# A change to a kernel

A Trainium2 kernel in Tile for eight cores. Each change is traced through the code before it is run; then its result is given, and at the end why.

## The inputs

From the reference program:

~~~python
kernel_name = 'mk_prb_d1_jaxref_r8_7cb9b8'
~~~

The reference program's inputs, by name, type and shape, before any split over the cores:

~~~text
L0_attn_x: bfloat16 [32, 256, 128]
L0_attn_nm_w1: bfloat16 [128, 128]
L0_attn_nm_b1: bfloat16 [128]
L0_attn_nm_w2: bfloat16 [128, 128]
L0_attn_nm_b2: bfloat16 [128]
L0_attn_q_w: bfloat16 [128, 128]
L0_attn_q_b: bfloat16 [128]
L0_attn_k_w: bfloat16 [128, 128]
L0_attn_k_b: bfloat16 [128]
L0_attn_v_w: bfloat16 [128, 128]
L0_attn_v_b: bfloat16 [128]
L0_ffn_gate_w: bfloat16 [16, 128]
L0_ffn_expert_bias: bfloat16 [16]
L0_ffn_w_gate: bfloat16 [16, 128, 128]
L0_ffn_w_up: bfloat16 [16, 128, 128]
L0_ffn_w_down: bfloat16 [16, 128, 128]
L0_ffn_shared_gate_w: bfloat16 [128, 128]
L0_ffn_shared_up_w: bfloat16 [128, 128]
L0_ffn_shared_down_w: bfloat16 [128, 128]
~~~

## The kernel

This version passes the check below.

~~~python
import concourse.bass as bass
import concourse.tile as tile
from concourse import mybir
from concourse.libnrt import PhysicalAddress
from concourse.replica_groups import get_dma_mask_from_physical, logical_to_physical_core_id
F32 = mybir.dt.float32
BF = mybir.dt.bfloat16
ALU = mybir.AluOpType
ACT = mybir.ActivationFunctionType
AX = mybir.AxisListType
ENG = mybir.EngineType
P = 128
D = 128
NE = 16
NT = 8
NC = 2
CT = 4
CH = 512
NEG = -1.0e30
EPS = 1e-5
ROUTE = 2.826
def input_shard_spec():
    return {"L0_attn_x": (("core_a", "core_b", "hbm"), None, None)}
def _full(t):
    return t[tuple(slice(None) for _ in t.shape)]
def _route(arm, src_rank, dst_rank):
    base = arm.logical - arm.logical % 8
    node = arm.pa.node_id
    src = logical_to_physical_core_id(base + src_rank, node)
    dst = logical_to_physical_core_id(base + dst_rank, node)
    pa = PhysicalAddress.from_phys(dst, node)
    return pa, get_dma_mask_from_physical(src, dst)
def kernel(tc: tile.TileContext, ins: dict, outs: list) -> None:
    nc = tc.nc
    out = outs[0]
    A = lambda n: _full(ins["L0_attn_" + n])
    Fn = lambda n: _full(ins["L0_ffn_" + n])
    from contextlib import ExitStack
    with ExitStack() as es:
        cst = es.enter_context(tc.tile_pool(name="cst", bufs=1))
        wk = es.enter_context(tc.tile_pool(name="wk", bufs=3))
        dr = es.enter_context(tc.tile_pool(name="dr", bufs=1, space=bass.MemoryType.DRAM))
        ps = es.enter_context(tc.tile_pool(name="ps", bufs=1, space=bass.MemoryType.PSUM))
        es.enter_context(tc.manual_schedule())
        def bank(tag, dt=F32, n=512, p=P):
            return ps.tile([p, n], dt, name="b" + tag, tag=tag, bufs=2)
        x_sb = cst.tile([P, NT, D], BF, name="x_sb")
        xd = A("x").flatten_outer_dims().rearrange("(t p) d -> p t d", t=NT)
        aw = cst.tile([P, 5, D], BF, name="aw")
        w1, w2, qw, kw, vw = [aw[:, i, :] for i in range(5)]
        gw_n = cst.tile([NE, D], BF, name="gw_n")
        brow = cst.tile([3, D], BF, name="brow")
        vrow = cst.tile([1, D + NE], BF, name="vrow")
        warm = cst.tile([1, 1], F32, name="warm")
        nc.vector.memset(warm[:], 1.0)
        nc.scalar.activation(out=warm[:], in_=warm[:], func=ACT.Sqrt)
        shw = cst.tile([P, 3, D], BF, name="shw")
        names = [("shared_gate_w", "w_gate"), ("shared_up_w", "w_up"), ("shared_down_w", "w_down")]
        wt = [cst.tile([P, NE, D], BF, name=f"wt{k}") for k in range(3)]
        def wdma(k, q):
            src = Fn(names[k][1])[8 * q:8 * q + 8].rearrange("e i d -> (e i) d")
            dst = wt[k][:, 8 * q:8 + 8 * q, :].rearrange("p e i -> p (e i)").unsqueeze(1)
            nc.sync.dma_start_transpose(out=dst, in_=src)
        for t in (0, 2):
            nc.sync.dma_start(out=x_sb[:, t:t + 2, :], in_=xd[:, t:t + 2, :])
        nc.sync.dma_start(out=x_sb[:, 4:8, :], in_=xd[:, 4:8, :])
        nc.scalar.dma_start(out=qw, in_=A("q_w")[:, :])
        nc.scalar.dma_start(out=kw, in_=A("k_w")[:, :])
        nc.scalar.dma_start(out=vw, in_=A("v_w")[:, :])
        nc.scalar.dma_start(out=vrow[:, 0:D], in_=A("v_b").unsqueeze(0))
        nc.sync.dma_start(out=w1, in_=A("nm_w1")[:, :])
        for k in range(2):
            nc.sync.dma_start(out=shw[:, k, :], in_=Fn(names[k][0])[:, :])
        wdma(0, 0)
        wdma(1, 0)
        nc.sync.dma_start(out=shw[:, 2, :], in_=Fn(names[2][0])[:, :])
        wdma(2, 0)
        xm = cst.tile([P, CT, 2 * D], BF, name="xm")
        nc.sync.dma_start(out=xm[:], in_=A("x").flatten_outer_dims().rearrange("(b p j) d -> p b (j d)", b=CT, j=2))
        for k in range(3):
            wdma(k, 1)
        idf = cst.tile([P, P], F32, name="idf")
        nc.vector.memset(idf[:], 0.0)
        mhalf = cst.tile([P, CT], F32, name="mhalf")
        nc.gpsimd.memset(mhalf[:], -0.5)
        eps_t = cst.tile([P, 1], F32, name="eps_t")
        nc.gpsimd.memset(eps_t[:], EPS)
        wz = cst.tile([P, CH], BF, name="wz")
        nc.vector.memset(wz[:], 0.0)
        ones = cst.tile([1, P], BF, name="ones")
        nc.gpsimd.memset(ones[:], 1.0)
        nc.gpsimd.affine_select(out=idf[:], in_=idf[:], compare_op=ALU.not_equal, fill=1.0,
                                base=0, pattern=[[-1, P]], channel_multiplier=1)
        idb = cst.tile([P, P], BF, name="idb")
        nc.vector.tensor_copy(out=idb[:], in_=idf[:])
        nc.gpsimd.dma_start(out=w2, in_=A("nm_w2")[:, :])
        for i, n in enumerate(["nm_b1", "nm_b2", "q_b"]):
            nc.gpsimd.dma_start(out=brow[i:i + 1, :], in_=A(n).unsqueeze(0))
        nc.gpsimd.dma_start(out=gw_n[:], in_=Fn("gate_w")[:, :])
        nc.gpsimd.dma_start(out=vrow[:, D:D + NE], in_=Fn("expert_bias").unsqueeze(0))
        KW = 160
        masks = []
        for s in range(2):
            mk = cst.tile([P, KW], F32, name=f"mask{s}")
            nc.gpsimd.memset(mk[:], 0.0)
            masks.append(mk)
        KS = 352
        pz = cst.tile([P, 3 * 512 + 2 * KS], BF, name="pz")
        pz5 = pz[:, 0:4 * 512].rearrange("p (b k) -> p b k", b=4)
        nc.vector.memset(pz5[:, :, KW:KS], 0.0)
        def pzt(t):
            return pz[:, t * 256:(t + 1) * 256]
        wb = bank("y")
        def spin(k, n=CH):
            for _ in range(k):
                nc.tensor.matmul(wb[:, 0:n], lhsT=wz[:, 0:P], rhs=wz[:, 0:n], start=True, stop=True, skip_group_check=True)
        xh = cst.tile([P, NC, CH], BF, name="xh")
        xl = cst.tile([P, NC, CH], BF, name="xl")
        xb = cst.tile([P, CT, 2 * D], F32, name="xb")
        ebias = cst.tile([P, NE], F32, name="ebias")
        ct_dr = dr.tile([NC, NE, CH], BF, name="ct_dr")
        cb = [cst.tile([P, NE, CH], BF, name=f"cb{c}") for c in range(NC)]
        scale = 1.0 / float(D) ** 0.5
        S = [dict() for _ in range(NC)]
        def tl(c, shape, dt, name):
            t = cst.tile(shape, dt, name=f"{name}{c}")
            S[c][name] = t
            return t
        wts = cst.tile([P, 3, D], BF, name="wts")
        st = cst.tile([P, NT, 6], F32, name="st")
        mv = cst.tile([P, NT, 2], F32, name="mv")
        sd = cst.tile([P, NT], F32, name="sd")
        rs = cst.tile([P, NT], F32, name="rs")
        xn = cst.tile([P, NT, D], F32, name="xn")
        def stats(t0, t1):
            for t in range(t0, t1):
                nc.vector.bn_stats(out=st[:, t, :], in_=x_sb[:, t, :])
                if t > t0:
                    nc.vector.bn_aggr(out=mv[:, t - 1, :], in_=st[:, t - 1, :])
            nc.vector.bn_aggr(out=mv[:, t1 - 1, :], in_=st[:, t1 - 1, :])
        nm = cst.tile([P, NT], F32, name="nm")
        def xnorm_pool(t):
            nc.gpsimd.tensor_scalar(out=xn[:, t, :], in0=x_sb[:, t, :], scalar1=nm[:, t:t + 1],
                                    scalar2=rs[:, t:t + 1], op0=ALU.add, op1=ALU.mult)
        def xnorm(t, eng):
            eng.tensor_scalar(out=xn[:, t, :], in0=x_sb[:, t, :], scalar1=mv[:, t, 0:1],
                              scalar2=rs[:, t:t + 1], op0=ALU.subtract, op1=ALU.mult)
        def trans(c):
            tp = bank("g")
            for t in range(CT):
                nc.tensor.transpose(tp[:, t * P:(t + 1) * P], xn[:, c * CT + t, :], idf[:])
            nc.scalar.copy(out=xh[:, c, :], in_=tp[:])
            return tp
        def low(c, tp):
            nc.vector.tensor_tensor(out=xl[:, c, :], in0=tp[:], in1=xh[:, c, :], op=ALU.subtract)
        def hid_hi(c):
            hp = bank("p")
            nc.tensor.matmul(hp[:], lhsT=w1, rhs=xh[:, c, :], start=True, stop=False)
            return hp
        def hid_lo(c, hp):
            nc.tensor.matmul(hp[:], lhsT=w1, rhs=xl[:, c, :], start=False, stop=True)
            hT = tl(c, [P, CH], BF, "hT")
            nc.scalar.activation(out=hT[:], in_=hp[:], func=ACT.Relu, bias=bcf[:, 0:1])
        def gate_mm(c, tag):
            gp = bank(tag)
            for t in range(CT):
                sl = slice(t * P, (t + 1) * P)
                o = gp[:, t * NE:(t + 1) * NE]
                nc.tensor.matmul(o, lhsT=xh[:, c, sl], rhs=gwt[:], start=(t == 0), stop=False, skip_group_check=True)
                nc.tensor.matmul(o, lhsT=xl[:, c, sl], rhs=gwt[:], start=False, stop=True, skip_group_check=True)
            sg = tl(c, [P, CT, NE], F32, "sg")
            nc.scalar.activation(out=sg[:].rearrange("p t e -> p (t e)"), in_=gp[:, 0:CT * NE], func=ACT.Tanh, scale=0.5)
        def gate_sel(c):
            sg = S[c]["sg"]
            eng = nc.vector if c == 0 else nc.gpsimd
            eng.tensor_scalar(out=sg[:], in0=sg[:], scalar1=0.5, scalar2=0.5, op0=ALU.mult, op1=ALU.add)
            yield
            sel = tl(c, [P, CT, NE], F32, "sel")
            eng.tensor_tensor(out=sel[:], in0=sg[:], in1=ebias[:].unsqueeze(1).to_broadcast([P, CT, NE]), op=ALU.add)
            yield
            m8 = tl(c, [P, CT, 8], F32, "m8")
            rep = tl(c, [P, CT, NE], F32, "rep")
            for t in range(CT):
                nc.vector.max(out=m8[:, t, :], in_=sel[:, t, :])
            for t in range(CT):
                nc.vector.match_replace(out=rep[:, t, :], in_to_replace=m8[:, t, :], in_values=sel[:, t, :], imm_value=-3.0e38)
            yield
            nc.vector.scalar_tensor_tensor(out=rep[:], in0=rep[:], scalar=-2.9e38, in1=sg[:], op0=ALU.is_lt, op1=ALU.mult)
            yield
            sm = tl(c, [P, CT], F32, "sm")
            nc.vector.tensor_reduce(out=sm[:], in_=rep[:], axis=AX.X, op=ALU.add)
            yield
            nc.vector.reciprocal(out=sm[:], in_=sm[:])
            yield
            cw = tl(c, [P, CT, NE], BF, "cw")
            nc.vector.scalar_tensor_tensor(out=cw[:], in0=rep[:], scalar=ROUTE,
                                           in1=sm[:].unsqueeze(2).to_broadcast([P, CT, NE]), op0=ALU.mult, op1=ALU.mult)
            yield
            tb = bank("y", BF, 1024)
            for t in range(CT):
                nc.tensor.transpose(tb[0:NE, t * P:(t + 1) * P], cw[:, t, :], idb[:])
            if c == 0:
                nc.tensor.transpose(tb[:, 4 * P:5 * P], shw[:, 2, :], idb[:])
            yield
            ctt = tl(c, [NE, CH], BF, "ctt")
            nc.vector.tensor_copy(out=ctt[:], in_=tb[0:NE, 0:CH])
            if c == 0:
                nc.scalar.copy(out=wts[:, 2, :], in_=tb[:, 4 * P:5 * P])
            (nc.gpsimd if c == 0 else nc.sync).dma_start(out=ct_dr[c], in_=ctt[:])
            near = 6 if c == 0 else 0
            for e in range(near):
                nc.sync.dma_start(out=cb[c][:, e, :], in_=ctt[e:e + 1, :].unsqueeze(1).broadcast_to([1, P, CH]))
            for a, b in ((6, 9), (9, 12), (12, 16)) if c == 0 else ((0, 4), (4, 8), (8, 12), (12, 16)):
                nc.sync.dma_start(out=cb[c][:, a:b, :], in_=ct_dr[c][a:b].unsqueeze(0).broadcast_to([P, b - a, CH]))
            yield
        def step(g, n=1):
            for _ in range(n):
                next(g, None)
        def query(c):
            hT = S[c]["hT"]
            qp = bank("p")
            nc.tensor.matmul(qp[:], lhsT=a_hi[:], rhs=hT[:], start=True, stop=False)
            nc.tensor.matmul(qp[:], lhsT=a_lo[:], rhs=hT[:], start=False, stop=True)
            qT = tl(c, [P, CH], BF, "qT")
            nc.scalar.activation(out=qT[:], in_=qp[:], func=ACT.Identity, bias=cq[:])
        def value(c):
            hT = S[c]["hT"]
            vp = bank("p")
            for t in range(CT):
                nc.tensor.matmul(vp[:, t * P:(t + 1) * P], lhsT=hT[:, t * P:(t + 1) * P], rhs=wv[:],
                                 start=(t == 0), stop=True, skip_group_check=True)
            v = S[c]["v"]
            nc.scalar.copy(out=v[:, :, 0:D], in_=vp[:].rearrange("p (t d) -> p t d", t=CT))
        def score_mm(c, b, tag):
            hT, qT = S[c]["hT"], S[c]["qT"]
            sp = bank(tag)
            for s in range(2):
                t = 2 * b + s
                k0 = b * 256 + (96 if s else 0)
                nc.tensor.matmul(sp[:, s * KW:(s + 1) * KW], lhsT=qT[:, t * P:(t + 1) * P], rhs=hT[:, k0:k0 + KW],
                                 start=(s == 0), stop=True, skip_group_check=True)
            return sp
        def score_max(c, b, sp):
            mx, sc = S[c]["mx"], S[c]["sc"]
            for s in range(2):
                t = 2 * b + s
                nc.vector.tensor_tensor_reduce(out=sc[:, t, :], in0=sp[:, s * KW:(s + 1) * KW], in1=masks[s][:], scale=1.0,
                                               scalar=-3.0e38, op0=ALU.add, op1=ALU.max, accum_out=mx[:, t:t + 1])
        def score_sub(c, b):
            ts = slice(2 * b, 2 * b + 2)
            sc = S[c]["sc"][:, ts, :]
            nc.gpsimd.tensor_tensor(out=sc, in0=sc, in1=S[c]["mx"][:, ts].unsqueeze(2).to_broadcast([P, 2, KW]), op=ALU.subtract)
        def soft_exp(c, b):
            o = (2 * c + b) * 512
            dst = pz[:, o:o + 2 * KS].rearrange("p (s k) -> p s k", s=2)[:, :, 0:KW]
            nc.scalar.activation(out=dst, in_=S[c]["sc"][:, 2 * b:2 * b + 2, :], func=ACT.Exp, scale=scale)
        pT = cst.tile([P, 2, NC * CH], BF, name="pT")
        p_dr = dr.tile([NC, CH, 256], BF, name="p_dr")
        def probs_t():
            for c in range(NC):
                nc.sync.dma_start(out=p_dr[c].rearrange("(t p) k -> p t k", t=CT),
                                  in_=pz[:, c * CT * 256:(c + 1) * CT * 256].rearrange("p (t k) -> p t k", t=CT))
            for c in range(NC):
                nc.sync.dma_start_transpose(out=pT[:, :, c * CH:(c + 1) * CH], in_=p_dr[c])
        def attend(c, b):
            pv = bank("p")
            for t in range(2):
                for k in range(2):
                    nc.tensor.matmul(pv[:, t * (D + 1):(t + 1) * (D + 1)], lhsT=pT[:, k, c * CH + b * 256 + t:c * CH + (b + 1) * 256:2], rhs=S[c]["v"][:, 2 * b + k, :],
                                     start=(t == 0 and k == 0), stop=(k == 1), skip_group_check=True)
            rv = cst.tile([P, 2], F32, name=f"rv{c}{b}")
            pw = pv[:, 0:2 * (D + 1)].rearrange("p (t d) -> p t d", t=2)
            nc.vector.reciprocal(out=rv[:], in_=pw[:, :, D])
            for t in range(2):
                o = xb[:, 2 * c + b, t * D:(t + 1) * D]
                nc.vector.scalar_tensor_tensor(out=o, in0=pw[:, t, 0:D], scalar=rv[:, t:t + 1], in1=o, op0=ALU.mult, op1=ALU.add)
        for c in range(NC):
            tl(c, [P, CT], F32, "mx")
            tl(c, [P, CT, KW], F32, "sc")
            v = tl(c, [P, CT, D + 1], BF, "v")
        PIECES = [(0, 0, 4), (1, 0, 2), (1, 2, 2)]
        NP = len(PIECES)
        recv = [cst.tile([P, 8, n * D], BF, name=f"recv{m}") for m, (_, _, n) in enumerate(PIECES)]
        res = [cst.tile([P, n // 2, 2 * D], BF, name=f"res{m}") for m, (_, _, n) in enumerate(PIECES)]
        od = _full(out).flatten_outer_dims().rearrange("(r t) d -> r t d", r=8)
        cc = None
        def open_cc():
            nonlocal cc
            cc = es.enter_context(tc.collective(replica_groups=[list(range(8))], shared_outs=[r_[:] for r_ in recv], sems=NP + 3))
        yc = [None] * NP
        blocks = [(0, [0], (0, 0, 4)), (1, [0], (1, 0, 4))]
        for m, (c, ft, n) in enumerate(PIECES):
            per = CT // n
            for i in range(NE // per):
                ge = list(range(1 + per * i, 1 + per * (i + 1)))
                split = m == NP - 1 and ge[-1] == NE
                blocks += [(m, [e], PIECES[m]) for e in ge] if split else [(m, ge, PIECES[m])]
        NB = len(blocks)
        H = [None] * NB
        XC = [None] * NB
        BOTH = (15, 21, 25, 31, 33)
        POOLED = [b for b in range(13, NB) if b == 13 or b % 2 == 0 or b in BOTH or b >= NB - 4]
        EVAC = [2, 3, 4] + [b for b in range(9, NB) if b != 12 and (b not in POOLED or b in BOTH)]
        def scale_in(b):
            m, ge, (c, ft, n) = blocks[b]
            N, W = n * P, len(ge) * n * P
            tok = slice(ft * P, ft * P + N)
            xc = wk.tile([P, CH], BF, name="xc", bufs=6)
            nc.gpsimd.tensor_tensor(out=xc[:, 0:W].rearrange("p (e t) -> p e t", t=N),
                                    in0=xh[:, c, tok].unsqueeze(1).to_broadcast([P, len(ge), N]),
                                    in1=cb[c][:, ge[0] - 1:ge[-1], tok], op=ALU.mult)
            XC[b] = xc
        UB = [None] * NB
        UP = [None] * NB
        def proj(b, k, o):
            m, ge, (c, ft, n) = blocks[b]
            N = n * P
            tok = slice(ft * P, ft * P + N)
            for i, e in enumerate(ge):
                src = XC[b][:, i * N:(i + 1) * N] if k == 1 and b in POOLED else xh[:, c, tok]
                nc.tensor.matmul(o[:, i * N:(i + 1) * N], lhsT=wt[k][:, e - 1, :] if e else wts[:, k, :], rhs=src,
                                 start=(i == 0), stop=True, skip_group_check=True)
        GP = [None] * NB
        def gate_proj(b):
            GP[b] = bank("g")
            proj(b, 0, GP[b])
        def up_mm(b, tag):
            UP[b] = bank(tag)
            proj(b, 1, UP[b])
        def gu(b, late=False):
            m, ge, (c, ft, n) = blocks[b]
            N, W = n * P, len(ge) * n * P
            tok = slice(ft * P, ft * P + N)
            if GP[b] is None:
                gate_proj(b)
            gp = GP[b]
            if UP[b] is None:
                up_mm(b, "u" if b % 2 == 0 or b < 13 else "p")
            up = UP[b]
            s = wk.tile([P, CH], BF, name="s", bufs=4)
            nc.scalar.activation(out=s[:, 0:W], in_=gp[:, 0:W], func=ACT.Silu)
            UB[b] = (s, up, W)
            if not late:
                uev(b)
        def uev(b):
            s, up, W = UB[b]
            if b in EVAC:
                u_ = wk.tile([P, CH], BF, name="ub", bufs=4)
                nc.scalar.copy(out=u_[:, 0:W], in_=up[:, 0:W])
                UB[b] = (s, u_, W)
        def hm(b, eng=nc.vector):
            s, u_, W = UB[b]
            if b == 1:
                h = cst.tile([P, CH], BF, name="hs")
            else:
                h = wk.tile([P, CH], BF, name="h", bufs=12)
            eng.tensor_tensor(out=h[:, 0:W], in0=s[:, 0:W], in1=u_[:, 0:W], op=ALU.mult)
            H[b] = h
        def resid(b):
            nc.gpsimd.tensor_tensor(out=xb[:, b, :], in0=xm[:, b, :], in1=bv[:], op=ALU.add)
        def combine(b, eng=nc.vector):
            m, ge, (c, ft, n) = blocks[b]
            if ge[0] == 0 or b in POOLED:
                return
            N, W = n * P, len(ge) * n * P
            h2 = wk.tile([P, CH], BF, name="h2", bufs=8)
            eng.tensor_tensor(out=h2[:, 0:W].rearrange("p (e t) -> p e t", t=N), in0=H[b][:, 0:W].rearrange("p (e t) -> p e t", t=N),
                              in1=cb[c][:, ge[0] - 1:ge[-1], ft * P:ft * P + N], op=ALU.mult)
            H[b] = h2
        def y_bank(m):
            if yc[m] is None:
                yc[m] = bank("y")
                return True
            return False
        def down(b):
            m, ge, (c, ft, n) = blocks[b]
            N = n * P
            if b == 1:
                return
            if b > 1 and m > 0 and yc[m] is None:
                y_bank(m)
                for t in range(n):
                    o = ((PIECES[m][1] + t) // 2) * 2 * P + t % 2
                    nc.tensor.matmul(yc[m][:, t * D:(t + 1) * D], lhsT=H[1][:, o:o + 2 * P - 1:2], rhs=wts[:, 2, :],
                                     start=(t == 0), stop=False, skip_group_check=True)
            first = y_bank(m)
            for i, e in enumerate(ge):
                for t in range(n):
                    o = i * N + (t // 2) * 2 * P + t % 2
                    nc.tensor.matmul(yc[m][:, t * D:(t + 1) * D], lhsT=H[b][:, o:o + 2 * P - 1:2], rhs=wt[2][:, e - 1, :] if e else wts[:, 2, :],
                                     start=(first and i == 0 and t == 0), stop=(e == NE), skip_group_check=True)
            if ge[-1] == NE:
                finish(m)
        def finish(m):
            c, ft, n = PIECES[m]
            N = n * P
            nb, b0 = n // 2, (c * CT + ft) // 2
            nc.vector.tensor_tensor(out=res[m][:], in0=yc[m][:, 0:n * D].rearrange("p (b e) -> p b e", b=nb),
                                    in1=xb[:, b0:b0 + nb, :], op=ALU.add)
            base = (c * CT + ft) * P
            groups = [(cc.sems[m], 1, 8)] if m < NP - 1 else [(cc.sems[m + g], r0, r1) for g, (r0, r1) in enumerate([(1, 3), (3, 5), (5, 7), (7, 8)])]
            last = m == NP - 1
            for arm in tc.SwitchCoreId(engines=[ENG.Pool, ENG.SP] + ([ENG.Activation] if last else []), n=128):
                r = arm.logical % 8
                if r == 0:
                    if m == 0:
                        cc.wait_entry_barrier(synchronizes=[r_[:] for r_ in recv])
                    for g, (sem, r0, r1) in enumerate(groups):
                        tot = sum(_route(arm, q, 0)[1].bit_count() for q in range(r0, r1))
                        cc.wait_inc(sem, tot, acquire=[recv[m][:, r0:r1, :]])
                        if g == 0:
                            nc.sync.dma_start(out=od[0, base:base + N].rearrange("(b p j) d -> p b (j d)", p=P, j=2), in_=res[m][:])
                        for b in range(nb):
                            for q0, q1 in ((1, 4), (4, 8)) if m < NP - 1 else ((r0, r1),):
                                (nc.scalar if last and g % 2 else nc.sync).dma_start(out=od[q0:q1, base + b * 256:base + (b + 1) * 256].rearrange("q (p j) d -> p q (j d)", j=2),
                                                  in_=recv[m][:, q0:q1, b * 2 * D:(b + 1) * 2 * D])
                else:
                    pa, mask = _route(arm, r, 0)
                    sem = [sm for sm, r0, r1 in groups if r0 <= r < r1][0]
                    cc.remote_dma(recv[m][:, r, :], res[m][:].rearrange("p b e -> p (b e)"), remote_sem=sem,
                                  pid=pa.pnc, routing_id=pa.rid, dma_engine_mask=mask)
        spin(7)
        t0 = bank("g", BF, 1024)
        nc.tensor.transpose(t0[:, 0:P], w2, idb[:])
        stats(0, 2)
        stats(2, 4)
        nc.gpsimd.tensor_scalar(out=nm[:, 0:CT], in0=mv[:, 0:CT, 0], scalar1=-1.0, scalar2=0.0, op0=ALU.mult, op1=ALU.add)
        nc.scalar.activation(out=sd[:, 0:CT], in_=mv[:, 0:CT, 1], func=ACT.Sqrt, bias=eps_t[:])
        nc.scalar.activation(out=warm[:], in_=warm[:], func=ACT.Silu)
        w2t = cst.tile([P, P], BF, name="w2t")
        nc.vector.tensor_copy(out=w2t[:], in_=t0[:, 0:P])
        spin(1)
        t1 = bank("g")
        nc.tensor.matmul(t1[:, 0:128], lhsT=qw, rhs=w2t[:], start=True, stop=True, skip_group_check=True)
        nc.tensor.matmul(t1[:, 128:256], lhsT=kw, rhs=w2t[:], start=False, stop=True, skip_group_check=True)
        nc.vector.reciprocal(out=rs[:, 0:CT], in_=sd[:, 0:CT])
        xnorm_pool(3)
        for t in (0, 1, 2):
            xnorm(t, nc.vector)
        t9 = bank("p", BF, 1024)
        nc.tensor.transpose(t9[:, 0:3], brow[:], idb[0:3, 0:3])
        nc.tensor.transpose(t9[:, 4:4 + NE], gw_n[:], idb[0:NE, 0:NE])
        bcf = cst.tile([P, 3], F32, name="bcf")
        nc.vector.tensor_copy(out=bcf[:], in_=t9[:, 0:3])
        bcol = cst.tile([P, 3], BF, name="bcol")
        nc.vector.tensor_copy(out=bcol[:], in_=t9[:, 0:3])
        gwt = cst.tile([P, NE], BF, name="gwt")
        nc.vector.tensor_copy(out=gwt[:], in_=t9[:, 4:4 + NE])
        tp0 = trans(0)
        t3 = bank("y")
        nc.tensor.matmul(t3[:, 128:256], lhsT=w2t[:], rhs=vw, start=True, stop=True, skip_group_check=True)
        nc.tensor.matmul(t3[:, 0:1], lhsT=qw, rhs=bcol[:, 1:2], start=False, stop=True, skip_group_check=True)
        t6 = bank("u", BF, 1024)
        for k in range(2):
            nc.tensor.transpose(t6[:, k * P:(k + 1) * P], shw[:, k, :], idb[:])
        b2r = cst.tile([P, P], BF, name="b2r")
        nc.gpsimd.tensor_copy(out=b2r[:], in_=bcol[:, 1:2].to_broadcast([P, P]))
        for s, mk in enumerate(masks):
            off = 32 * s
            nc.gpsimd.affine_select(out=mk[:], in_=mk[:], compare_op=ALU.is_ge, fill=NEG,
                                    base=32 - off, pattern=[[1, KW]], channel_multiplier=-1)
            nc.gpsimd.affine_select(out=mk[:], in_=mk[:], compare_op=ALU.is_ge, fill=NEG,
                                    base=32 + off, pattern=[[-1, KW]], channel_multiplier=1)
        for c in range(NC):
            nc.gpsimd.memset(S[c]["v"][:, :, D:D + 1], 1.0)
        wqk = cst.tile([P, 256], F32, name="wqk")
        nc.scalar.copy(out=wqk[:], in_=t1[:, 0:256])
        stats(4, 6)
        nc.vector.tensor_copy(out=wts[:, 0:2, :].rearrange("p k d -> p (k d)"), in_=t6[:, 0:2 * P])
        spin(1)
        hp0 = hid_hi(0)
        low(0, tp0)
        stats(6, 8)
        bq = cst.tile([P, 1], F32, name="bq")
        nc.vector.tensor_tensor(out=bq[:], in0=t3[:, 0:1], in1=bcf[:, 2:3], op=ALU.add)
        nc.vector.tensor_scalar(out=nm[:, CT:NT], in0=mv[:, CT:NT, 0], scalar1=-1.0, scalar2=None, op0=ALU.mult)
        nc.gpsimd.tensor_scalar(out=rs[:, CT:NT], in0=mv[:, CT:NT, 1], scalar1=EPS, scalar2=None, op0=ALU.add)
        nc.gpsimd.tensor_tensor(out=rs[:, CT:NT], in0=rs[:, CT:NT], in1=mhalf[:], op=ALU.pow)
        xnorm_pool(7)
        xnorm_pool(6)
        gu(0)
        hid_lo(0, hp0)
        gate_mm(0, "y")
        t2 = bank("p")
        nc.tensor.matmul(t2[:, 0:128], lhsT=wqk[:, 0:128], rhs=wqk[:, 128:256], start=True, stop=True, skip_group_check=True)
        nc.tensor.matmul(t2[:, 128:129], lhsT=wqk[:, 128:256], rhs=bq[:], start=False, stop=True, skip_group_check=True)
        gu(2)
        t4 = bank("p")
        nc.tensor.matmul(t4[:, 0:128], lhsT=b2r[:], rhs=vw, start=True, stop=False, skip_group_check=True)
        nc.tensor.matmul(t4[:, 0:128 + NE], lhsT=ones[:], rhs=vrow[:], start=False, stop=True, skip_group_check=True)
        g0, g1 = gate_sel(0), gate_sel(1)
        a_hi = cst.tile([P, P], BF, name="a_hi")
        nc.vector.tensor_copy(out=a_hi[:], in_=t2[:, 0:128])
        a_lo = cst.tile([P, P], BF, name="a_lo")
        nc.vector.tensor_tensor(out=a_lo[:], in0=t2[:, 0:128], in1=a_hi[:], op=ALU.subtract)
        cq = cst.tile([P, 1], F32, name="cq")
        nc.vector.tensor_copy(out=cq[:], in_=t2[:, 128:129])
        nc.vector.tensor_copy(out=ebias[:], in_=t4[:, 128:128 + NE])
        bv = cst.tile([P, 2 * D], F32, name="bv")
        nc.vector.tensor_copy(out=bv[:, 0:D], in_=t4[:, 0:128])
        step(g0, 2)
        for t in (4, 5):
            xnorm(t, nc.vector)
        step(g0, 1)
        hm(0)
        step(g0, 1)
        query(0)
        gu(3, late=True)
        tp1 = trans(1)
        uev(3)
        hm(2, nc.gpsimd)
        hp1 = hid_hi(1)
        low(1, tp1)
        step(g0, 3)
        wv = cst.tile([P, P], BF, name="wv")
        nc.vector.tensor_copy(out=wv[:], in_=t3[:, 128:256])
        gu(1)
        hid_lo(1, hp1)
        sp0 = score_mm(0, 0, "p")
        score_max(0, 0, sp0)
        score_sub(0, 0)
        gate_mm(1, "y")
        gate_proj(4)
        step(g0, 1)
        hm(3)
        gu(4, late=True)
        step(g0, 1)
        hm(1)
        query(1)
        uev(4)
        sp1 = score_mm(0, 1, "p")
        score_max(0, 1, sp1)
        score_sub(0, 1)
        gu(5)
        sp0 = score_mm(1, 0, "p")
        score_max(1, 0, sp0)
        score_sub(1, 0)
        hm(4)
        gu(6)
        sp1 = score_mm(1, 1, "p")
        score_max(1, 1, sp1)
        score_sub(1, 1)
        step(g1, 2)
        hm(5)
        hm(6)
        gate_proj(7)
        gate_proj(8)
        up_mm(7, "u")
        up_mm(8, "u")
        nc.gpsimd.tensor_copy(out=bv[:, D:2 * D], in_=bv[:, 0:D])
        nc.scalar.activation(out=warm[:], in_=warm[:], func=ACT.Exp)
        for c in range(NC):
            for b in range(2):
                soft_exp(c, b)
        probs_t()
        gu(7)
        gu(8)
        down(0)
        combine(2)
        combine(3)
        combine(4, nc.gpsimd)
        combine(6, nc.gpsimd)
        resid(0)
        down(2)
        down(3)
        step(g1, 1)
        combine(5)
        up_mm(9, "p")
        up_mm(10, "p")
        down(5)
        down(4)
        step(g1, 4)
        scale_in(13)
        resid(1)
        gu(9)
        hm(7)
        combine(7)
        down(6)
        gu(10)
        hm(8)
        step(g1, 2)
        combine(8)
        gu(11)
        hm(9)
        extra = {
            12: [lambda: resid(2)],
            16: [lambda: value(0)],
            13: [lambda: resid(3)],
            17: [lambda: open_cc(), lambda: attend(0, 0)],
            18: [lambda: attend(0, 1)],
            20: [lambda: value(1)],
            22: [lambda: attend(1, 0)],
            25: [lambda: attend(1, 1)],
        }
        c_at, d_at, x_at, h_at = {}, {}, {}, {}
        for b in range(NB):
            pooled = b in POOLED
            if b >= 10:
                h_at.setdefault(max(b, 10), []).append(b)
            ct_ = b + (0 if pooled else 1)
            if b < 7:
                continue
            if b > 8:
                c_at.setdefault(max(ct_, 10), []).append(b)
            lag = 4 if b == NB - 5 else 3 if b < NB - 2 else 1
            d_at.setdefault(max(ct_ + lag, max(d_at, default=0)), []).append(b)
            if pooled and b > 13:
                x_at.setdefault(max(b - 4, 10), []).append(b)
        for i in range(10, NB + 6):
            for b in x_at.get(i, []):
                scale_in(b)
            if 11 < i < NB:
                gu(i)
            for f in extra.get(i, []):
                f()
            for b in h_at.get(i, []):
                hm(b)
            for b in c_at.get(i, []):
                combine(b)
            for b in d_at.get(i, []):
                down(b)
~~~

## The check

Each version is built for the chip and then run in the instruction-level simulator with its race detector on. The run must end, and the outputs must be finite and agree with the reference within bounds. A version can fail by a data race, a semaphore race, a deadlock, NaN or inf, wrong values, a read of memory that it has not written, or a refusal by the build. The simulator fills memory that was never written with NaN and refuses most reads of bytes that still belong to an earlier tile. Tile gives a tile its slot at its first write; tiles of one tag take their slots in the order in which the code first writes them, while other ready work may be reordered; a deadlock over slots is found when the kernel is built. The race detector takes semaphore waits and drains, with what follows from them, as order. Queue order serves between TensorE's matmuls and transposes, except in the row-tile case below; on another engine it does not order a compute instruction's write after an earlier compute instruction's read, whatever the distance. It also counts as data races, when nothing orders them, two engines on one PSUM bank and 32-partition quadrant, reads included; two matmuls from different row tiles of one tiling mode into one bank and quadrant; and two Pool instructions in which different Q7 cores both read or both write the same 16 partitions, the cores being counted from each operand's start partition. A wait on an engine's compute instruction covers its earlier compute instructions. Most reads of SBUF or PSUM bytes last written under another tensor's name are refused, padding included.

## Change 1, to the kernel above

~~~diff
--- before.py
+++ after.py
@@ -212,6 +212,8 @@
                 nc.sync.dma_start(out=cb[c][:, e, :], in_=ctt[e:e + 1, :].unsqueeze(1).broadcast_to([1, P, CH]))
             for a, b in ((6, 9), (9, 12), (12, 16)) if c == 0 else ((0, 4), (4, 8), (8, 12), (12, 16)):
                 nc.sync.dma_start(out=cb[c][:, a:b, :], in_=ct_dr[c][a:b].unsqueeze(0).broadcast_to([P, b - a, CH]))
+                if (c, a) == (1, 4):
+                    probs_x()
             yield
         def step(g, n=1):
             for _ in range(n):
@@ -260,6 +262,7 @@
             for c in range(NC):
                 nc.sync.dma_start(out=p_dr[c].rearrange("(t p) k -> p t k", t=CT),
                                   in_=pz[:, c * CT * 256:(c + 1) * CT * 256].rearrange("p (t k) -> p t k", t=CT))
+        def probs_x():
             for c in range(NC):
                 nc.sync.dma_start_transpose(out=pT[:, :, c * CH:(c + 1) * CH], in_=p_dr[c])
         def attend(c, b):
@@ -300,7 +303,7 @@
         XC = [None] * NB
         BOTH = (15, 21, 25, 31, 33)
         POOLED = [b for b in range(13, NB) if b == 13 or b % 2 == 0 or b in BOTH or b >= NB - 4]
-        EVAC = [2, 3, 4] + [b for b in range(9, NB) if b != 12 and (b not in POOLED or b in BOTH)]
+        EVAC = [2, 3] + [b for b in range(9, NB) if b != 12 and (b not in POOLED or b in BOTH)]
         def scale_in(b):
             m, ge, (c, ft, n) = blocks[b]
             N, W = n * P, len(ge) * n * P
@@ -321,8 +324,8 @@
                 nc.tensor.matmul(o[:, i * N:(i + 1) * N], lhsT=wt[k][:, e - 1, :] if e else wts[:, k, :], rhs=src,
                                  start=(i == 0), stop=True, skip_group_check=True)
         GP = [None] * NB
-        def gate_proj(b):
-            GP[b] = bank("g")
+        def gate_proj(b, tag="g"):
+            GP[b] = bank(tag)
             proj(b, 0, GP[b])
         def up_mm(b, tag):
             UP[b] = bank(tag)
@@ -522,7 +525,7 @@
         gate_mm(1, "y")
         gate_proj(4)
         step(g0, 1)
-        hm(3)
+        hm(3, nc.gpsimd)
         gu(4, late=True)
         step(g0, 1)
         hm(1)
@@ -545,6 +548,9 @@
         hm(6)
         gate_proj(7)
         gate_proj(8)
+        up_mm(9, "p")
+        up_mm(10, "p")
+        gate_proj(9, "y")
         up_mm(7, "u")
         up_mm(8, "u")
         nc.gpsimd.tensor_copy(out=bv[:, D:2 * D], in_=bv[:, 0:D])
@@ -565,8 +571,6 @@
         down(3)
         step(g1, 1)
         combine(5)
-        up_mm(9, "p")
-        up_mm(10, "p")
         down(5)
         down(4)
         step(g1, 4)
@@ -584,12 +588,11 @@
         hm(9)
         extra = {
             12: [lambda: resid(2)],
-            16: [lambda: value(0)],
-            13: [lambda: resid(3)],
-            17: [lambda: open_cc(), lambda: attend(0, 0)],
-            18: [lambda: attend(0, 1)],
-            20: [lambda: value(1)],
-            22: [lambda: attend(1, 0)],
+            17: [lambda: value(0)],
+            18: [lambda: open_cc(), lambda: attend(0, 0)],
+            19: [lambda: attend(0, 1)],
+            21: [lambda: value(1)],
+            23: [lambda: attend(1, 0)],
             25: [lambda: attend(1, 1)],
         }
         c_at, d_at, x_at, h_at = {}, {}, {}, {}
~~~

### Trace

1. The hunks in order.
   - `gate_sel`: for c=1, after chunk (4,8), it calls `probs_x()`, which transposes `p_dr` into `pT` on SP.
   - `probs_t` is split; the transposes become `probs_x`.
   - `EVAC` loses block 4, so `hm(4)` reads a "u" bank directly.
   - `gate_proj` gains a `tag` parameter.
   - `hm(3)` moves to Pool.
   - `up_mm(9,"p")`, `up_mm(10,"p")` and the new `gate_proj(9,"y")` are placed before `up_mm(7,"u")`; the later `up_mm` pair is deleted.
   - `extra`: `value(0)` moves 16→17, `open_cc` and `attend(0,0)` 17→18, `attend(0,1)` 18→19, `value(1)` 20→21, `attend(1,0)` 22→23; the entry `13: [lambda: resid(3)]` is gone.

2. Is `probs_x` reached, and after the writes of `p_dr`? The `gate_sel` yields are: scale, sel, max/replace, stt, reduce, reciprocal, cw, tb, ctt with DMAs, nine in all. g1 is stepped 2, 1, 4, 2, total 9, so the ninth segment runs inside the last `step(g1, 2)`. Its loop for c=1 visits a=0, 4, 8, 12, and `(c, a) == (1, 4)` holds once. `probs_t()` stands earlier, right after `soft_exp`. The DRAM tile `p_dr` carries the dependency, which Tile turns into semaphore waits. The inner `for c` is local to `probs_x`. All plain transposes stay on the SP stream, so the two-stream corruption that the Trainium skill's DMA page describes does not arise. The first reader of `pT` is `attend(0,0)` at i=18, later in the code. This closes.

3. Block 4 without evacuation: can the "u" slots lock? The first writes in "u" run t6, UP0, UP2, UP3, UP1, UP4, UP5, UP6, UP7, UP8. UP4 takes the slot that UP3 leaves after `uev(3)`, which precedes `gate_mm(1)`. UP5 takes UP1's slot after `hm(1)`, written before `gu(5)`. UP6 needs UP4 released by `hm(4)`, and the code has `hm(4)` then `gu(6)`. UP7 and UP8 follow `hm(5)` and `hm(6)`. No writer waits on a later reader. `hm(4)` runs on VectorE with `s` in SBUF and `up` in PSUM, one PSUM input, which the skill's PSUM page allows. The now empty `uev(4)` call is harmless.

4. `hm(3, nc.gpsimd)`: is a PSUM operand given to Pool? Block 3 stays in `EVAC`; `gu(3, late=True)` is followed by `uev(3)`, which replaces `UB[3]` with the SBUF tile `u_`. Both inputs and `h` are SBUF tiles from partition 0 over 128 partitions, so each Q7 core keeps its own 16. `combine(3)` on VectorE reads the result through a Tile dependency. Legal.

5. The early projections of blocks 9 and 10. Blocks 2–17 carry one expert each with W=512, so block 9 uses expert 8, `wt[k][:, 7, :]`. Neither 9 nor, for the gate, 10 needs a scaled `xc` at this place: 9 is not in `POOLED`. Block 10 is even: is it pooled? The list ranges from 13, so no. `up_mm` therefore reads `xh[:, 0, ...]`, already written by `trans(0)`.
   - "p": UP9 and UP10 follow the scores (1,0) and (1,1), whose readers `score_max` are written earlier. They are released by `uev` in `gu(9)` and `gu(10)`, before any later "p" tile (UP13) is wanted.
   - "y": the order is wb, t3, gate 0, gate 1, tb0, GP9, yc[0], tb1. GP9 takes a slot whose readers (the tanh of gate 1, or the tb0 copies) are all earlier. yc[0] comes at `down(0)`. tb1 needs GP9 released; its reader is the Silu in `gu(9)`, written before `step(g1, 2)`. `gu(9)` itself waits on nothing from tb1. No cycle.
   - "g": GP7 and GP8 hold the two slots, and `gu(7)`, `gu(8)` read them before GP10. `if GP[b] is None` keeps block 9 from being projected twice.

6. The shifted loop entries. First trip: i=10 has no `extra`. At i=17 `value(0)` takes a "p" bank after `gu(17)`, whose block is in `EVAC`. At i=18 `open_cc` and `attend(0,0)` run, at 19 `attend(0,1)`. Block 17 is not pooled, so its down falls at 18+3=21, and `finish(0)` there follows both attends and `open_cc`. Block 25 is pooled, down at 28; `attend(1,0)` at 23 precedes `finish(1)`. `finish(2)` comes with block 34, after 25. These orders hold.

7. The deleted `resid(3)`: who writes `xb[:, 3, :]` first? `xb` is `cst.tile([P, CT, 2 * D], F32)`, CT=4. Its writers are `resid(b)`, with `out=xb[:, b, :]`, and `attend`. Printed calls after the change: `resid(0)` and `resid(1)` in straight code, `12: [lambda: resid(2)]` in the table. A search of the added lines finds no `resid(3)`. `EVAC`, `scale_in` and the other helpers do not write `xb`, and there is no memset of it.

8. The reader of index 3. At i=25 `attend(1,1)` runs: `o = xb[:, 2 * c + b, t * D:(t + 1) * D]` gives `xb[:, 3, 0:128]` for t=0 and `xb[:, 3, 128:256]` for t=1. The instruction has `in1=o` and `op1=ALU.add`, so it reads 128 fp32 elements on every partition before it writes them. For index 3 those bytes have had no writer. The other three attends read indices 0, 1, 2, written by their `resid`. The simulator fills such bytes with NaN, so the sum would also be NaN and `finish(2)` would carry it into `res[2]`; the unwritten read stands before that.

9. Weighing. The queue, slot and engine changes close, so neither a build deadlock nor a race is shown to come earlier. The read of `xb[:, 3, :]` without `resid(3)` is certain on every schedule and on every core. The forecast is a read of never-written memory, with NaN as its nearest alternative name.

Verdict before the run: it reads memory that it has not written, or goes out of bounds (chance of passing: 3 in 100).

### Result

The version read memory that it had not written, or went out of bounds.

~~~text
concourse.bass_interp.WorkerFailure: Worker process crashed during simulation: 1 (exit code 1), 2 (exit code 1), 3 (exit code 1), 4 (exit code 1), 5 (exit code 1), 6 (exit code 1), 7 (exit code 1), 8 (exit code 1)
Worker 1 raised RuntimeError: Attempt to read data for sbuf tensor xb_168 (id: 28) accessed memory that's uninitialized
(The other workers' errors are in this exception's `raised`, and on stderr.)
~~~

## Trying a fix

Steps 7 and 8 already found this fault. The message names `xb_168` (id: 28), the tile `xb`: `attend(1, 1)` reads `xb[:, 3, :]` as `in1=o`, and the deleted `resid(3)` was its only first writer. The repair restores that entry at 13, well before trip 25.

~~~diff
--- before.py
+++ after.py
@@ -589,4 +589,5 @@
         extra = {
             12: [lambda: resid(2)],
+            13: [lambda: resid(3)],
             17: [lambda: value(0)],
             18: [lambda: open_cc(), lambda: attend(0, 0)],
~~~

With `resid(3)` at trip 13, all four indices of `xb` are written on Pool from `xm` and `bv` before their attends, and Tile orders the add in `attend(1, 1)` after it. The call takes no new tile and no PSUM slot. The slot orders in "u", "p", "y" and "g" close by count with the moved projections. What remains is a second fault, in timing or in the transposes now placed between the `cb` loads, that the early stop hid. Chance of passing: 90 in 100.

The patched version passed the check.

The run confirms that the one restored entry gives index 3 of `xb` its first value, and the check found no second fault behind the stop; the patched version was not run on a chip. It cures the fault and gives up only the removal of that entry. The moved transposes, `hm(3)` on Pool and the early projections passed together; none was tested alone.

## Why change 1 failed

The rule comes from the check: bytes that were never written may as a rule not be read by an add, and an in-place add reads its output slice first. Before the change, `resid(3)` at 13 stood ahead of the attend at 25 and protected these lines.

A chip would be harmed (not run): whatever bytes lay there would replace the residual and value bias, and `finish(2)` adds them into the output.

The trace in hindsight. Steps 7 and 8 decided it, and both hold: step 7 counted the remaining `resid` calls, step 8 followed index 3 to `in1=o`. Recounted: nine `gate_sel` segments against g1 steps 2+1+4+2; 35 blocks, downs of 17, 25 and 34 at 21, 28 and 35. The patched version passes with only the `resid(3)` line added, so the moved transposes, the unevacuated block 4, `hm(3)` on Pool, and GP9 in "y" are accepted together by this check. No step rested on left-out lines.

To carry over. When a change reshuffles a table of deferred calls, count each indexed call before and after; here a dropped `resid(3)` left an in-place `attend` as the first access to its slice.
